# A change to a kernel

A Trainium2 kernel in raw Bass. Each change is traced through the code before it is run; then its result is given, and at the end why.

## The inputs

The reference program's inputs, by name, type and shape:

~~~text
L0_attn_x: float32 [4, 256, 256]
L0_attn_Wq: float32 [256, 256]
L0_attn_Wkv_down: float32 [64, 256]
L0_attn_Wk_up: float32 [256, 64]
L0_attn_Wv_up: float32 [256, 64]
L0_attn_Wo: float32 [256, 256]
L0_ffn_w_fc: float32 [1024, 256]
L0_ffn_w_proj: float32 [256, 1024]
~~~

## The kernel

This version passes the check below. Parts that the changes do not touch are left out, as marked.

~~~python
import concourse.bass as bass
from concourse import mybir
from contextlib import ExitStack
B, T, C, L, H, F = 4, 256, 256, 64, 16, 1024
HD = C // H
P = 128
WINDOW, SINK = 64, 4
TT_ = T // P
CC = C // P
FC = F // P
G = 4
NT = H // G
BLK = 64
VW = HD + 1
QB = 128.0
# ... lines 16 to 23 stand in the diff
    bf16, fp16 = mybir.dt.bfloat16, mybir.dt.float16
    ALU = mybir.AluOpType
# ... lines 26 to 28 left out
    with ctx:
        def sb(name, shape, dt):
            return ctx.enter_context(nc.sbuf_tensor(name, shape, dt))
        def sem(name):
            return ctx.enter_context(nc.semaphore(name))
# ... lines 34 to 37 left out
        mask1 = sb("mask1", [P, T - BLK], bf16)
        msink = sb("msink", [P, H * SINK], bf16)
        bias = sb("bias", [BIAS_ROWS, 2 * H + 1, P], bf16)
        mov = sb("mov", [BIAS_ROWS, T], bf16)
        rowlo = sb("rowlo", [P, 1], fp32)
# ... lines 43 to 49 stand in the diff
        wvu_r = sb("wvu_r", [P, CC, L], fp32)
# ... lines 51 to 78 stand in the diff
        ve1 = sb("ve1", [P, TT_], fp32)
        rs1 = sb("rs1", [P, TT_], fp32)
# ... lines 81 to 86 left out
        gx = sb("gx", [P, TT_], fp32)
        gxr = sb("gxr", [P, TT_], fp32)
# ... lines 89 to 99 stand in the diff
        KL = sb("KL", [P, NT, T], fp16)
        BDH = sb("BDH", [P, NT, P], fp16)
        BDL = sb("BDL", [P, NT, P], fp16)
        VH = sb("VH", [P, 3, H, VW], fp16)
        VL = sb("VL", [P, 3, H, VW], fp16)
        vs32 = sb("vs32", [H * SINK, H, HD], fp32)
        VSH = sb("VSH", [H * SINK, H, VW], fp16)
# ... lines 107 to 112 left out
        EH = sb("EH", [P, G, NT, T], fp16)
        EL = sb("EL", [P, G, NT, T], fp16)
        ES32 = sb("ES32", [H * SINK, T], fp32)
        ESH = sb("ESH", [H * SINK, T], fp16)
# ... lines 117 to 123 stand in the diff
        gl = sb("gl", [P, TT_, F], fp32)
        sth = sb("sth", [P, TT_, 2, 6], fp32)
# ... lines 126 to 137 left out
        ring = [ctx.enter_context(nc.psum_tensor(f"ring{i}", [P, 2, 512], fp32)) for i in range(3)]
        aux = ctx.enter_context(nc.psum_tensor("aux", [P, 512], fp32))
        acc = ctx.enter_context(nc.psum_tensor("acc", [P, 512], fp32))
        def stage(name, per):
            return sem(name), per, 0
        primed = []
        def primed_stage(name, per):
            primed.append(sem(name))
            return primed[-1], per, 1
        ld_id = sem("ld_id"); ld_const = sem("ld_const"); ld_w = [sem(f"ld_w{n}") for n in ("q", "kv", "ku", "vu", "o")]; ld_wf = sem("ld_wf"); ld_wp = sem("ld_wp")
        ld_x = stage("ld_x", 16); ld_res = stage("ld_res", 16); st_out = primed_stage("st_out", 16)
        memsets = sem("memsets")
# ... lines 150 to 162 stand in the diff
        gx_ok = stage("gx_ok", TT_); tx_ok = stage("tx_ok", TT_); a1_ok = stage("a1_ok", 1)
        pool_f = stage("pool_f", 4)
        s1 = stage("s1", 6); s1s = stage("s1s", 1); red1 = primed_stage("red1", 6); red1s = stage("red1s", 1)
# ... lines 166 to 172 stand in the diff
        xa_ok = primed_stage("xa_ok", TT_); o_ok = primed_stage("o_ok", TT_)
        DF, DB = 9, 11
        dve_f = stage("dve_f", DF); dve_b = stage("dve_b", DB)
        def wait(eng, st, b, k=None):
            s, per, start = st
            v = b * per + (per if k is None else k) + start
            if not isinstance(v, int) or v > start:
                eng.wait_ge(s, v)
        def wait_before(eng, st, b):
            wait(eng, st, b, 0)
# ... lines 183 to 187 left out
        out_v = out.rearrange("b (i p) c -> b p i c", p=P)
        USES = (
# ... lines 190 to 196 stand in the diff
        NU = len(USES)
        assert NU % 3 == 0
        AT = {(n, i): u for u, (n, i, _) in enumerate(USES)}
        def take(eng, name, i, b, back, front):
            u = AT[(name, i)]
# ... lines 202 to 232 left out
        def _(sp):
# ... lines 234 to 237 left out
            for dst, src in ((rowlo, c_rowlo), (gmask, c_gmask), (vsmask, c_vsmask), (idh, c_idh), (VSH, c_vsones),
# ... lines 239 to 241 left out
                sp.dma_start(view, src).then_inc(ld_const, 16)
            def body(b, back, front):
# ... lines 244 to 246 left out
                if back:
                    wait_before(sp, xa_ok, b)
                    sp.dma_start(xres[:], x_v[b]).then_inc(ld_res[0], 16)
# ... lines 250 to 254 left out
        def _(pool):
            for n, (dst, v) in enumerate(((neghalf, -0.5), (wsq, 0.0), (ones, 1.0), (BDH, 0.0), (BDL, 0.0),
                                          (VH, 1.0), (VL, 0.0), (VSL, 0.0))):
                nc.gpsimd.memset(dst[:], v).then_inc(memsets, 1)
            pool.wait_ge(memsets, N_SET)
# ... lines 260 to 268 stand in the diff
                wait(pool, exh, b, r + 1)
                if r == 0:
                    wait_before(pool, pv, b)
                at = (slice(None), slice(2 * gp, 2 * gp + 2), slice(2 * tp, 2 * tp + 2))
                nc.gpsimd.tensor_tensor(EL[at].rearrange("p g t q -> p g (t q)"), E32[:, r % 2],
                                        EH[at].rearrange("p g t q -> p g (t q)"), ALU.subtract).then_inc(el_ok[0], 1)
            def body(b, back, front):
                if front:
                    f = b + 1
                    wait_apart(pool, var1, f)
                    nc.gpsimd.tensor_scalar(ve1[:], mv1[:, :, 1], LN_EPS, None, ALU.add).then_inc(pool_f[0], 1)
                    wait(pool, pool_f, f, 1)
                    nc.gpsimd.tensor_tensor(rs1[:], ve1[:], neghalf[:, 0:TT_], ALU.pow).then_inc(rstd1[0], 1)
# ... lines 282 to 284 left out
                if front:
                    wait_apart(pool, gx_ok, f)
                    nc.gpsimd.tensor_scalar(ve2[:], mv2[:, :, 1], FFN_EPS, None, ALU.add).then_inc(pool_f[0], 1)
                    wait(pool, pool_f, f, 2)
                    nc.gpsimd.tensor_tensor(rs2[:], ve2[:], neghalf[:, 0:TT_], ALU.pow).then_inc(pool_f[0], 1)
                    wait(pool, pool_f, f, 3)
                    nc.gpsimd.tensor_tensor(ga1[:], rs2[:], gx[:], ALU.mult).then_inc(pool_f[0], 1)
# ... lines 292 to 296 left out
                    nc.gpsimd.tensor_scalar(a1[:], ga1[:], gam128[:, 0:1], None, ALU.mult).then_inc(a1_ok[0], 1)
                if back:
# ... lines 299 to 301 left out
                    nc.gpsimd.tensor_tensor(ESL[:], ES32[:], ESH[:], ALU.subtract).then_inc(els[0], 1)
                    for i in range(TT_):
                        wait_apart(pool, gh_ok, b, i + 1)
                        nc.gpsimd.tensor_scalar(veh[:, i:i + 1], mvh[:, i, 1:2], FFN_EPS, None, ALU.add).then_inc(pool_b[0], 1)
                        wait(pool, pool_b, b, 3 * i + 1)
                        nc.gpsimd.tensor_tensor(rsh[:, i:i + 1], veh[:, i:i + 1], neghalf[:, 0:1], ALU.pow).then_inc(pool_b[0], 1)
                        wait(pool, pool_b, b, 3 * i + 2)
                        nc.gpsimd.tensor_tensor(ga2[:, i:i + 1], rsh[:, i:i + 1], gh[:, i:i + 1], ALU.mult).then_inc(pool_b[0], 1)
# ... lines 310 to 312 left out
                        nc.gpsimd.tensor_scalar(a2[:, i:i + 1], ga2[:, i:i + 1], gam128[:, 1:2], None, ALU.mult).then_inc(a2_ok[0], 1)
            schedule(pool, body)
        @block.scalar
        def _(act):
            for n, (dst, src) in enumerate(((wq_r[:], wq.rearrange("(c p) k -> p c k", p=P)), (wkv_r[:], wkv),
                                            (wku_r[:], wku.rearrange("(c p) k -> p c k", p=P)),
# ... lines 319 to 325 stand in the diff
                rows = w.shape[0]
# ... lines 327 to 345 stand in the diff
                    for i in range(TT_):
                        wait(act, fc, b, i + 1)
# ... lines 348 to 350 left out
                        nc.scalar.activation(gl[:, i, :], ring[AT[("fc", i)] % 3][:].rearrange("p a n -> p (a n)"),
                                             ACT.Gelu, scale=a1[:, i:i + 1]).then_inc(gelu[0], 1)
                    for r in range(4):
# ... lines 354 to 358 left out
                        src = ring[AT[("p2", r)] % 3]
# ... lines 360 to 363 left out
                        nc.scalar.activation(E32[:, r % 2], src[:], ACT.Exp, scale=un[:, 0:1]).then_inc(ex[0], 1)
                        nc.scalar.activation(EH[at].rearrange("p g t q -> p g (t q)"), src[:], ACT.Exp, scale=un[:, 0:1]).then_inc(exh[0], 1)
                    wait(act, s2s, b)
                    for e in (ES32, ESH):
                        nc.scalar.activation(e[:], aux[0:H * SINK, 0:T], ACT.Exp, scale=un[0:H * SINK, 0:1]).then_inc(exs[0], 1)
# ... lines 369 to 371 left out
                if front:
                    wait(act, tr_x, f)
# ... lines 374 to 380 stand in the diff
                    if not back:
                        weights()
# ... lines 383 to 391 stand in the diff
                    nc.scalar.activation(qh[:], ring[AT[("f_q", 0)] % 3][:].rearrange("p a n -> p (a n)"), ACT.Copy).then_inc(qh_ok[0], 1)
                    wait(act, mm_k, f)
# ... lines 394 to 400 stand in the diff
                    else:
# ... lines 402 to 408 stand in the diff
                    for i in range(TT_):
                        wait(act, tr_h, b, i + 1)
                        if i == 0:
                            wait_before(act, pr, b)
                        nc.scalar.activation(t2h[:, i].rearrange("p k n -> p (k n)"), ring[AT[("t2T", i)] % 3][:].rearrange("p a n -> p (a n)"),
# ... lines 414 to 420 stand in the diff
                    nc.scalar.activation(tern[:, 1, c * C:(c + 1) * C], wpr_r[:, c // 4, (c % 4) * C:(c % 4 + 1) * C], ACT.Abs,
                                         accum_out=wsum[:, 1, c:c + 1]).then_inc(w_abs, 1)
            def weights_transposed():
                for c in range(CC):
                    act.wait_ge(w_tr, 4 + c)
                    nc.scalar.activation(fcT[:, c, :], ring[1 + c][:, 0, :].bitcast(fp16), ACT.Copy).then_inc(w_ev, 1)
            schedule(act, body)
        @block.vector
        def _(dve):
            def flat(t):
                return t.rearrange("p a n -> p (a n)")
            pro = [0]
            def did_pro(ins):
                pro[0] += 1
                ins.then_inc(dve_pro, 1)
            def settle_pro():
# ... lines 437 to 453 stand in the diff
                                        apply_absolute_value=True).then_inc(w_abs, 1)
            def weights():
                dve.wait_ge(w_tot, 1)
                did_pro(nc.vector.tensor_reduce(out=gam[:], in_=acc[:, 0:2 * FC].rearrange("p (a c) -> p a c", a=2), axis=AX.X, op=ALU.add))
                settle_pro()
                nc.vector.tensor_scalar(gam128[:], gam[:], 1.0 / (F * C * QB), None, ALU.mult).then_inc(means, 1)
# ... lines 460 to 464 left out
            def ternary(n):
# ... lines 466 to 468 left out
                nc.vector.scalar_tensor_tensor(out=tern[:, n], in0=w, scalar=thr[:, n:n + 1], in1=neg_t[:, n],
                                               op0=ALU.is_gt, op1=ALU.subtract).then_inc(w_tern, 1)
            def second_transposed():
                for j, slot in enumerate((acc, aux)):
                    dve.wait_ge(w_tr, 6 + j)
                    nc.vector.tensor_copy(prT[:, 4 * j:4 * j + 4, :], slot[:].bitcast(fp16).rearrange("p (k c) -> p k c", k=4)).then_inc(w_ev, 1)
            def body(b, back, front):
# ... lines 476 to 482 left out
                if back:
                    for r in range(6):
                        wait(dve, s1, b, r + 1)
                        src = ring[AT[("p1", r)] % 3]
# ... lines 487 to 502 left out
                    nc.vector.tensor_scalar(mhl[:, :, 0, :], mm[:], -1.0, None, ALU.mult).then_inc(m_ok[0], 1)
                    wait(dve, m_ok, b, 1)
                    nc.vector.scalar_tensor_tensor(out=mhl[:, :, 1, :], in0=mm[:], scalar=-1.0, in1=mhl[:, :, 0, :],
                                                   op0=ALU.mult, op1=ALU.subtract).then_inc(m_ok[0], 1)
                    wait(dve, mT, b)
                    wait_before(dve, s2s, b)
                    nc.vector.tensor_copy(mov[BLK:BLK + 2 * H, :], aux[BLK:BLK + 2 * H, 0:T // 2].bitcast(bf16)).then_inc(mT_ok[0], 1)
                if front:
# ... lines 511 to 520 left out
                    if back:
                        wait(dve, tr_x, b)
                    for i in range(TT_):
                        nc.vector.tensor_scalar(xn[:, i, :], xin[:, i, :], mv1[:, i, 0:1], rs1[:, i:i + 1],
                                                ALU.subtract, ALU.mult).then_inc(xn_ok[0], 1)
# ... lines 526 to 541 left out
                    did(nc.vector.reciprocal(gxr[:], gx[:]), "f")
                    settle("f")
# ... lines 544 to 549 stand in the diff
                        wait(dve, gelu, b, i + 1)
                        for j in range(2):
                            did(nc.vector.bn_stats(sth[:, i, j, :], gl[:, i, 512 * j:512 * j + 512]), "b")
                        settle("b", wait_apart)
                        did(nc.vector.bn_aggr(mvh[:, i, :], flat(sth[:, i])), "b")
                        settle("b")
                        nc.vector.tensor_scalar(nmh[:, i:i + 1], mvh[:, i, 0:1], -1.0, None, ALU.mult).then_inc(nm_ok[0], 1)
                    for i in range(TT_):
# ... lines 558 to 561 left out
                                                apply_absolute_value=True).then_inc(gh_ok[0], 1)
                        wait(dve, gh_ok, b, i + 1)
                        did(nc.vector.reciprocal(ghr[:, i:i + 1], gh[:, i:i + 1]), "b")
                        settle("b")
                        nc.vector.tensor_scalar(t2s[:, i, :], ch[:, i, :], ghr[:, i:i + 1], QB, ALU.mult, ALU.mult).then_inc(t2[0], 1)
                if back:
                    for i in range(TT_):
                        wait(dve, pv, b, i + 1)
                        o = (acc if i == 0 else aux)[:, 0:H * VW].rearrange("p (h d) -> p h d", h=H)
                        did(nc.vector.reciprocal(rden[:, i, :], o[:, :, HD]), "b")
# ... lines 572 to 585 stand in the diff
                    wait(dve, qh_ok, f)
                    if not back:
                        dve.wait_ge(ld_const, N_CONST)
                        dve.wait_ge(memsets, N_SET)
                    nc.vector.scalar_tensor_tensor(out=flat(Q), in0=qh[:], scalar=rowlo[:, 0:1],
# ... lines 591 to 598 stand in the diff
                        o = bass.AP(o.tensor, o.offset, [o.ap[0], [P + SINK, NT], [NT * SINK, G], [1, SINK]])
# ... lines 600 to 610 stand in the diff
                    nc.vector.tensor_tensor(VSL[:, :, 0:HD], vs32[:], VSH[:, :, 0:HD], ALU.subtract).then_inc(vs_ok[0], 1)
# ... lines 612 to 614 left out
                if back:
                    for i in range(TT_):
# ... lines 617 to 626 stand in the diff
                        wait(dve, pr, b, i + 1)
                        wait(dve, a2_ok, b, i + 1)
                        nc.vector.scalar_tensor_tensor(out=ob[:, i, :], in0=acc[:, i * C:(i + 1) * C], scalar=a2[:, i:i + 1],
                                                       in1=xat[:, i, :], op0=ALU.mult, op1=ALU.add).then_inc(o_ok[0], 1)
                assert not front or steps["f"] == DF, steps
# ... lines 632 to 634 left out
        def _(pe):
            def flat(t):
                return t.rearrange("p a n -> p (a n)")
# ... lines 638 to 642 left out
            last.then_inc(w_tr, 1)
            pe.wait_ge(ld_w[1], 16)
            for c in range(CC):
                nc.tensor.transpose(ring[1][:, 0, c * L:(c + 1) * L], wkv_r[:, c * P:(c + 1) * P], idf[0:L, 0:L])
            for n, w in enumerate((wku_r, wvu_r)):
                pe.wait_ge(ld_w[2 + n], 16)
# ... lines 649 to 662 stand in the diff
                nc.tensor.matmul(acc[:, 0:2 * FC], ones[:], flat(wsum), start=True, stop=True).then_inc(w_tot, 1)
            def weights():
                wait(pe, q_ok, 0)
                wait(pe, kl_ok, 0)
                pe.wait_ge(w_tern, 1)
                for c in range(CC):
# ... lines 669 to 671 left out
                    last.then_inc(w_tr, 1)
                pe.wait_ge(w_tern, 2)
                pe.wait_ge(means, 1)
                wait(pe, vs_ok, 0, 1)
                for j, slot in enumerate((acc, aux)):
# ... lines 677 to 680 left out
                    last.then_inc(w_tr, 1)
                pe.wait_ge(w_ev, N_EV + 4)
                pe.wait_ge(ld_const, N_CONST)
            def body(b, back, front):
                f = b + 1
                def slot(name, i=0):
                    return take(pe, name, i, b, back, front)
                def fc_tile(i):
                    if i == 0:
                        wait(pe, th_ok, b); wait(pe, tl_ok, b)
# ... lines 691 to 696 left out
                if back:
                    wait(pe, q_ok, b); wait(pe, kh_ok, b)
# ... lines 699 to 712 left out
                    wait(pe, vs_ok, b)
# ... lines 714 to 726 left out
                    wait(pe, mT_ok, b); wait(pe, kl_ok, b)
# ... lines 728 to 746 left out
                    nc.tensor.matmul(aux[:, 0:T], bias[:, 2 * H, :], mov[:], start=True, stop=False, skip_group_check=True)
                    for t in range(NT):
                        for K in (BDH, BDL):
                            last = nc.tensor.matmul(aux[:, 0:T], K[:, t, :], Q[:, t, :], start=False,
                                                    stop=(t == NT - 1 and K is BDL), skip_group_check=True)
                    last.then_inc(s2s[0], 1)
# ... lines 753 to 759 stand in the diff
                            nc.tensor.transpose(s[:, 0, c * T + i * P:c * T + (i + 1) * P], xn[:, i, c * P:(c + 1) * P], idf[:])
                    wait(pe, tx_ok, f)
                    for c in range(CC):
# ... lines 763 to 790 stand in the diff
                    wait(pe, exh, b)
# ... lines 792 to 798 stand in the diff
                                             start=(n == 0), stop=False, skip_group_check=True)
                        for h in range(H):
                            t, g = divmod(h, G)
                            parts = ((0, P, 0, 0),) if i == 0 else ((0, BLK, P, 1), (BLK, BLK, P + BLK, 2))
                            for p0, m, q0, v in parts:
# ... lines 804 to 820 stand in the diff
                    for i in range(TT_):
                        wait(pe, t2, b, i + 1)
                        s = slot("t2T", i)
# ... lines 824 to 826 left out
                    wait(pe, y_ok, b)
                    if front:
                        wait(pe, vs_ok, f)
# ... lines 830 to 833 left out
                    for i in range(TT_):
                        wait(pe, t2h_ok, b, i + 1)
                        wait(pe, t2l_ok, b, i + 1)
                        for k in range(FC):
                            for src in (t2h, t2l):
# ... lines 839 to 849 stand in the diff
    import numpy as np
# ... lines 851 to 875 left out
    mov[0:BLK] = np.tile(np.eye(BLK), (1, T // BLK))
# ... lines 877 to 903 left out
~~~

## The check

Each version is built for the chip and then run in the instruction-level simulator with its race detector on. The run must end, and the outputs must be finite and agree with the reference within bounds. A version can fail by a data race, a semaphore race, a deadlock, NaN or inf, wrong values, a read of memory that it has not written, or a refusal by the build. The simulator fills memory that was never written with NaN and refuses most reads of bytes that still belong to an earlier tile.

## Change 1, to the kernel above

~~~diff
--- before.py
+++ after.py
@@ -16,8 +16,9 @@
 LN_EPS, FFN_EPS = 1e-5, 1e-6
 BIAS_ROWS = BLK + 2 * H + SINK
 MASKED = -(2.0 ** 100)
-TOP = 2.0 ** 14
-LEAST = 2.0 ** -56
+NORM = 2.0 ** 8
+KV_SCALE = 2.0 ** -6
+LEAST = 2.0 ** -32
 def layer_kernel(nc, x, wq, wkv, wku, wvu, wo, wfc, wproj, c_idf, c_idh, c_idb, c_mask0, c_mask1,
                  c_msink, c_bias, c_mov, c_rowlo, c_gmask, c_vsmask, c_vsones, out):
     fp32, fp32r = mybir.dt.float32, mybir.dt.float32r
@@ -43,7 +44,7 @@
         gmask = sb("gmask", [P, G], fp32)
         vsmask = sb("vsmask", [H * SINK, H], fp32)
         ones = sb("ones", [P, P], fp32)
-        neghalf = sb("neghalf", [P, 3], fp32)
+        neghalf = sb("neghalf", [P, 5], fp32)
         wq_r = sb("wq_r", [P, CC, C], fp32)
         wkv_r = sb("wkv_r", [L, C], fp32)
         wku_r = sb("wku_r", [P, CC, L], fp32)
@@ -51,28 +52,28 @@
         wo_r = sb("wo_r", [P, CC, C], fp32)
         wfc_r = sb("wfc_r", [P, FC, C], fp32)
         wpr_r = sb("wpr_r", [P, CC, F], fp32)
-        wqT = sb("wqT", [P, CC, H, 2, HD], fp32)
-        wkvT = sb("wkvT", [P, CC, L], fp32)
-        wkT = sb("wkT", [L, H, 2, HD], fp32)
-        wvT = sb("wvT", [L, C], fp32)
-        woT = sb("woT", [P, CC, C], fp32)
+        wqT = sb("wqT", [P, 2, CC, H, 2, HD], fp16)
+        wkvT = sb("wkvT", [P, 2, CC, L], fp16)
+        wkT = sb("wkT", [L, 2, H, 2, HD], fp16)
+        wvT = sb("wvT", [L, 2, C], fp16)
+        woT = sb("woT", [P, 2, CC, C], fp16)
         neg_t = sb("neg_t", [P, 2, FC * C], fp16)
         tern = sb("tern", [P, 2, FC * C], fp16)
         fcT = sb("fcT", [P, CC, F], fp16)
         prT = sb("prT", [P, FC, C], fp16)
         wsum = sb("wsum", [P, 2, FC], fp32)
-        wsq = sb("wsq", [P, 4, 2], fp32)
-        junk = sb("junk", [P, 4, CC * C], bf16)
-        frob = sb("frob", [P, 4], fp32)
-        uvw = sb("uvw", [P, 3], fp32)
-        ruvw = sb("ruvw", [P, 3], fp32)
-        buvw = sb("buvw", [P, 3], fp32)
-        sc = sb("sc", [P, 3], fp32)
-        un = sb("un", [P, 2], fp32)
         gam = sb("gam", [P, 2], fp32)
         thr = sb("thr", [P, 2], fp32)
         nthr = sb("nthr", [P, 2], fp32)
         gam128 = sb("gam128", [P, 2], fp32)
+        wsq = sb("wsq", [P, 5, 2], fp32)
+        junk = sb("junk", [P, 5, CC * C], bf16)
+        sq = sb("sq", [P, 5], fp32)
+        rsq = sb("rsq", [P, 5], fp32)
+        root = sb("root", [P, 5], fp32)
+        sc = sb("sc", [P, 5], fp32)
+        rr = sb("rr", [P, 2], fp32)
+        un = sb("un", [P, 2], fp32)
         xin = sb("xin", [P, TT_, C], fp32)
         st1 = sb("st1", [P, TT_, 6], fp32)
         mv1 = sb("mv1", [P, TT_, 2], fp32)
@@ -89,11 +90,14 @@
         ga1 = sb("ga1", [P, TT_], fp32)
         a1 = sb("a1", [P, TT_], fp32)
         txs = sb("txs", [P, TT_, C], fp32)
-        xnT = sb("xnT", [P, CC, T], fp32)
+        xhT = sb("xhT", [P, CC, T], fp16)
+        xlT = sb("xlT", [P, CC, T], fp16)
         thT = sb("thT", [P, CC, T], fp16)
         tlT = sb("tlT", [P, CC, T], fp16)
-        latT = sb("latT", [L, T], fp32)
-        latS = sb("latS", [L, H, SINK], fp32)
+        latH = sb("latH", [L, T], fp16)
+        latL = sb("latL", [L, T], fp16)
+        latSH = sb("latSH", [L, H, SINK], fp16)
+        latSL = sb("latSL", [L, H, SINK], fp16)
         qh = sb("qh", [P, NT * T], fp16)
         Q = sb("Q", [P, NT, T], fp16)
         KH = sb("KH", [P, NT, T], fp16)
@@ -117,7 +121,8 @@
         ESL = sb("ESL", [H * SINK, T], fp16)
         rden = sb("rden", [P, TT_, H], fp32)
         y = sb("y", [P, TT_, C], fp32)
-        yT = sb("yT", [P, CC, T], fp32)
+        yhT = sb("yhT", [P, CC, T], fp16)
+        ylT = sb("ylT", [P, CC, T], fp16)
         xres = sb("xres", [P, TT_, C], fp32)
         xat = sb("xat", [P, TT_, C], fp32)
         ob = sb("ob", [P, TT_, C], fp32)
@@ -150,13 +155,13 @@
         N_SET = 8
         N_CONST = 16 * 11
         passed = sem("passed")
-        w_tr = sem("w_tr"); w_ev = sem("w_ev"); w_sq = sem("w_sq"); w_sqtot = sem("w_sqtot"); bounds = sem("bounds"); roots = sem("roots"); scales = sem("scales"); undo = sem("undo"); w_abs = sem("w_abs"); w_tot = sem("w_tot"); w_tern = sem("w_tern")
+        w_tr = sem("w_tr"); w_ev = sem("w_ev"); w_sq = sem("w_sq"); w_lo = sem("w_lo"); w_sqtot = sem("w_sqtot"); bounds = sem("bounds"); roots = sem("roots"); scales = sem("scales"); undo = sem("undo"); w_abs = sem("w_abs"); w_tot = sem("w_tot"); w_tern = sem("w_tern")
         dve_pro = sem("dve_pro"); means = sem("means")
         pool_pro = sem("pool_pro")
         tr_x = stage("tr_x", 1); mm_lat = stage("mm_lat", 1); mm_q = stage("mm_q", 1)
         mm_k = stage("mm_k", 1); mm_v = stage("mm_v", 1); mm_vs = stage("mm_vs", 1)
-        xnT_ok = stage("xnT_ok", 1); th_ok = stage("th_ok", 1); tl_ok = stage("tl_ok", 1)
-        lat_ok = stage("lat_ok", 2); qh_ok = stage("qh_ok", 1); q_ok = stage("q_ok", 1)
+        xh_ok = stage("xh_ok", 1); xl_ok = stage("xl_ok", 1); th_ok = stage("th_ok", 1); tl_ok = stage("tl_ok", 1)
+        lath_ok = stage("lath_ok", 2); latl_ok = stage("latl_ok", 2); qh_ok = stage("qh_ok", 1); q_ok = stage("q_ok", 1)
         kh_ok = stage("kh_ok", 1); kl_ok = stage("kl_ok", 1); bd_ok = stage("bd_ok", 2)
         vh_ok = stage("vh_ok", 1); v_ok = stage("v_ok", 1); vs_ok = stage("vs_ok", 3)
         var1 = stage("var1", TT_); rstd1 = stage("rstd1", 1); xn_ok = stage("xn_ok", TT_)
@@ -166,7 +171,7 @@
         m_ok = stage("m_ok", 2); mT = primed_stage("mT", 1); mT_ok = stage("mT_ok", 1)
         s2 = stage("s2", 4); s2s = primed_stage("s2s", 1); ex = primed_stage("ex", 4); exh = stage("exh", 4); el_ok = primed_stage("el_ok", 4); exs = stage("exs", 2); els = stage("els", 1)
         pv = primed_stage("pv", TT_); y_ok = stage("y_ok", TT_); tr_y = primed_stage("tr_y", 1)
-        yT_ok = stage("yT_ok", 1); mm_wo = primed_stage("mm_wo", 1)
+        yh_ok = stage("yh_ok", 1); yl_ok = stage("yl_ok", 1); mm_wo = primed_stage("mm_wo", 1)
         fc = stage("fc", TT_); gelu = primed_stage("gelu", TT_); nm_ok = stage("nm_ok", TT_); ch_ok = stage("ch_ok", TT_); t2 = primed_stage("t2", TT_); gh_ok = stage("gh_ok", TT_)
         tr_h = stage("tr_h", TT_); t2h_ok = stage("t2h_ok", TT_); t2l_ok = primed_stage("t2l_ok", TT_)
         pr = primed_stage("pr", TT_); a2_ok = primed_stage("a2_ok", TT_); pool_b = stage("pool_b", 6)
@@ -190,7 +195,7 @@
             [("p1", r, [(red1, r + 1)]) for r in range(6)]
             + [("fc", i, [(gelu, i + 1)]) for i in range(TT_)]
             + [("p2", r, [(exh, r + 1)]) for r in range(4)]
-            + [("f_tr", 0, [(xnT_ok, 1), (th_ok, 1), (tl_ok, 1)]), ("f_q", 0, [(q_ok, 1)]),
+            + [("f_tr", 0, [(xl_ok, 1), (tl_ok, 1)]), ("f_q", 0, [(q_ok, 1)]),
                ("f_k", 0, [(kl_ok, 1)]), ("f_v", 0, [(v_ok, 1)])]
             + [("t2T", i, [(t2l_ok, i + 1)]) for i in range(TT_)]
         )
@@ -260,9 +265,9 @@
             for s in primed:
                 pool.sem_inc(s, 1)
             pool.wait_ge(bounds, 1)
-            nc.gpsimd.tensor_tensor(ruvw[:], uvw[:], neghalf[:], ALU.pow).then_inc(pool_pro, 1)
+            nc.gpsimd.tensor_tensor(rsq[:], sq[:], neghalf[:], ALU.pow).then_inc(pool_pro, 1)
             pool.wait_ge(pool_pro, 1)
-            nc.gpsimd.tensor_tensor(buvw[:], uvw[:], ruvw[:], ALU.mult).then_inc(roots, 1)
+            nc.gpsimd.tensor_tensor(root[:], sq[:], rsq[:], ALU.mult).then_inc(roots, 1)
             def low_half(b, r):
                 gp, tp = divmod(r, 2)
                 wait(pool, ex, b, r + 1)
@@ -319,7 +324,7 @@
                                             (wvu_r[:], wvu.rearrange("(c p) k -> p c k", p=P)),
                                             (wo_r[:], wo.rearrange("(c p) k -> p c k", p=P)))):
                 act.dma_start(dst, src).then_inc(ld_w[n], 16)
-            for n, w in enumerate((wq_r, wkv_r, wku_r, wvu_r)):
+            for n, w in enumerate((wq_r, wkv_r, wku_r, wvu_r, wo_r)):
                 act.wait_ge(ld_w[n], 16)
                 if n == 0:
                     act.wait_ge(memsets, N_SET)
@@ -327,19 +332,17 @@
                 flat = w[:].rearrange("p a k -> p (a k)") if len(w.shape) == 3 else w[:]
                 nc.scalar.activation(junk[0:rows, n, 0:flat.shape[1]], flat, ACT.Square, accum_out=wsq[0:rows, n, 0:1]).then_inc(w_sq, 1)
             act.wait_ge(w_tr, 1)
-            act.wait_ge(scales, 2)
+            act.wait_ge(scales, 1)
             for c in range(CC):
-                for d in range(2):
-                    nc.scalar.activation(wqT[:, c, :, d, :], ring[0][:, c, 0:C].rearrange("p (h e) -> p h e", h=H),
-                                         ACT.Copy, scale=sc[:, 0:1]).then_inc(w_ev, 1)
+                nc.scalar.activation(wqT[:, 0, c, :, :, :], ring[0][:, c, 0:C].rearrange("p (h e) -> p h e", h=H).unsqueeze(2).to_broadcast([P, H, 2, HD]),
+                                     ACT.Copy, scale=sc[:, 0:1]).then_inc(w_ev, 1)
             act.wait_ge(w_tr, 2)
-            nc.scalar.activation(wkvT[:], ring[1][:, 0, 0:CC * L].rearrange("p (c l) -> p c l", c=CC), ACT.Copy).then_inc(w_ev, 1)
-            for d in range(2):
-                nc.scalar.activation(wkT[:, :, d, :], ring[1][0:L, 1, 0:C].rearrange("p (h e) -> p h e", h=H),
-                                     ACT.Copy, scale=sc[0:L, 1:2]).then_inc(w_ev, 1)
-            nc.scalar.activation(wvT[:], ring[1][0:L, 1, C:2 * C], ACT.Copy, scale=sc[0:L, 2:3]).then_inc(w_ev, 1)
+            nc.scalar.activation(wkvT[:, 0], ring[1][:, 0, 0:CC * L].rearrange("p (c l) -> p c l", c=CC), ACT.Copy, scale=sc[:, 1:2]).then_inc(w_ev, 1)
+            nc.scalar.activation(wkT[:, 0], ring[1][0:L, 1, 0:C].rearrange("p (h e) -> p h e", h=H).unsqueeze(2).to_broadcast([L, H, 2, HD]),
+                                 ACT.Copy, scale=sc[0:L, 2:3]).then_inc(w_ev, 1)
+            nc.scalar.activation(wvT[:, 0], ring[1][0:L, 1, C:2 * C], ACT.Copy, scale=sc[0:L, 3:4]).then_inc(w_ev, 1)
             act.wait_ge(w_tr, 3)
-            nc.scalar.activation(woT[:], ring[2][:, :, 0:C], ACT.Copy).then_inc(w_ev, 1)
+            nc.scalar.activation(woT[:, 0], ring[2][:, :, 0:C], ACT.Copy, scale=sc[:, 4:5]).then_inc(w_ev, 1)
             def body(b, back, front):
                 f = b + 1
                 if back:
@@ -374,7 +377,7 @@
                     src = ring[AT[("f_tr", 0)] % 3]
                     if back:
                         wait(act, mm_q, b)
-                    nc.scalar.activation(xnT[:], src[:, 0, :].rearrange("p (c t) -> p c t", c=CC), ACT.Copy).then_inc(xnT_ok[0], 1)
+                    nc.scalar.activation(xhT[:], src[:, 0, :].rearrange("p (c t) -> p c t", c=CC), ACT.Copy).then_inc(xh_ok[0], 1)
                     if back:
                         wait(act, fc, b)
                     nc.scalar.activation(thT[:], src[:, 1, :].rearrange("p (c t) -> p c t", c=CC), ACT.Copy).then_inc(th_ok[0], 1)
@@ -383,9 +386,9 @@
                     wait(act, mm_lat, f)
                     if back:
                         wait(act, mm_vs, b)
-                    nc.scalar.activation(latT[:], aux[0:L, 0:T], ACT.Copy).then_inc(lat_ok[0], 1)
-                    nc.scalar.activation(latS[:], aux[0:L, 0:SINK].unsqueeze(1).to_broadcast([L, H, SINK]),
-                                         ACT.Copy).then_inc(lat_ok[0], 1)
+                    nc.scalar.activation(latH[:], aux[0:L, 0:T], ACT.Copy).then_inc(lath_ok[0], 1)
+                    nc.scalar.activation(latSH[:], aux[0:L, 0:SINK].unsqueeze(1).to_broadcast([L, H, SINK]),
+                                         ACT.Copy).then_inc(lath_ok[0], 1)
                     wait(act, mm_q, f)
                     if back:
                         wait(act, q_ok, b)
@@ -394,7 +397,7 @@
                     if back:
                         wait(act, s2s, b)
                     nc.scalar.activation(KH[:].rearrange("p t n -> p (t n)"), ring[AT[("f_k", 0)] % 3][:].rearrange("p a n -> p (a n)"),
-                                         ACT.Copy).then_inc(kh_ok[0], 1)
+                                         ACT.Copy, scale=KV_SCALE).then_inc(kh_ok[0], 1)
                     wait(act, mm_v, f)
                     if back:
                         wait(act, pv, b)
@@ -402,7 +405,7 @@
                         act.wait_ge(memsets, N_SET)
                     slot = ring[AT[("f_v", 0)] % 3]
                     nc.scalar.activation(VH[:, :, :, 0:HD], slot[:].rearrange("p a n -> p (a n)")[:, 0:3 * C]
-                                         .rearrange("p (j h d) -> p j h d", j=3, h=H), ACT.Copy).then_inc(vh_ok[0], 1)
+                                         .rearrange("p (j h d) -> p j h d", j=3, h=H), ACT.Copy, scale=KV_SCALE).then_inc(vh_ok[0], 1)
                     if not back:
                         weights_transposed()
                 if back:
@@ -414,7 +417,7 @@
                                              ACT.Copy).then_inc(t2h_ok[0], 1)
                     wait(act, tr_y, b)
                     wait_before(act, mm_wo, b)
-                    nc.scalar.activation(yT[:], aux[:].rearrange("p (c t) -> p c t", c=CC), ACT.Copy).then_inc(yT_ok[0], 1)
+                    nc.scalar.activation(yhT[:], aux[:].rearrange("p (c t) -> p c t", c=CC), ACT.Copy).then_inc(yh_ok[0], 1)
             def weights():
                 act.wait_ge(ld_wp, 16)
                 for c in range(FC):
@@ -437,17 +440,26 @@
                 dve.wait_ge(dve_pro, pro[0])
             def scale_factors():
                 dve.wait_ge(w_sqtot, 1)
-                did_pro(nc.vector.tensor_copy(frob[:], acc[:, 0:8].rearrange("p (a c) -> p a c", a=4)[:, :, 0]))
+                nc.vector.tensor_scalar(sq[:], acc[:, 0:10].rearrange("p (a c) -> p a c", a=5)[:, :, 0], LEAST, None, ALU.max).then_inc(bounds, 1)
+                dve.wait_ge(roots, 1)
+                nc.vector.tensor_scalar(sc[:], rsq[:], NORM, None, ALU.mult).then_inc(scales, 1)
+                did_pro(nc.vector.tensor_scalar(rr[:, 0:1], root[:, 0:1], root[:, 2:3], 1.0 / (NORM ** 2 * HD ** 0.5), ALU.mult, ALU.mult))
+                did_pro(nc.vector.tensor_scalar(rr[:, 1:2], root[:, 4:5], root[:, 3:4], NORM ** -2, ALU.mult, ALU.mult))
                 settle_pro()
-                did_pro(nc.vector.tensor_scalar(uvw[:, 0:1], frob[:, 0:1], float(C) / HD, LEAST, ALU.mult, ALU.max))
-                did_pro(nc.vector.tensor_scalar(uvw[:, 1:3], frob[:, 2:4], frob[:, 1:2], float(C), ALU.mult, ALU.mult))
-                settle_pro()
-                nc.vector.tensor_scalar(uvw[:, 1:3], uvw[:, 1:3], LEAST, None, ALU.max).then_inc(bounds, 1)
-                dve.wait_ge(roots, 1)
-                nc.vector.tensor_scalar(sc[:, 0:1], ruvw[:, 0:1], TOP / HD ** 0.5, None, ALU.mult).then_inc(scales, 1)
-                nc.vector.tensor_scalar(sc[:, 1:3], ruvw[:, 1:3], TOP, None, ALU.mult).then_inc(scales, 1)
-                nc.vector.tensor_scalar(un[:, 0:1], buvw[:, 0:1], buvw[:, 1:2], TOP ** -2, ALU.mult, ALU.mult).then_inc(undo, 1)
-                nc.vector.tensor_scalar(un[:, 1:2], buvw[:, 2:3], 1.0 / TOP, None, ALU.mult).then_inc(undo, 1)
+                nc.vector.tensor_scalar(un[:], rr[:], root[:, 1:2], 1.0 / (NORM * KV_SCALE), ALU.mult, ALU.mult).then_inc(undo, 1)
+            def weight_low_halves():
+                def low(ev, k, lo, src, hi):
+                    dve.wait_ge(w_ev, ev)
+                    nc.vector.scalar_tensor_tensor(out=lo, in0=src, scalar=sc[0:src.shape[0], k:k + 1], in1=hi,
+                                                   op0=ALU.mult, op1=ALU.subtract).then_inc(w_lo, 1)
+                for c in range(CC):
+                    for d in range(2):
+                        low(1 + c, 0, wqT[:, 1, c, :, d, :], ring[0][:, c, 0:C].rearrange("p (h e) -> p h e", h=H), wqT[:, 0, c, :, d, :])
+                low(3, 1, wkvT[:, 1], ring[1][:, 0, 0:CC * L].rearrange("p (c l) -> p c l", c=CC), wkvT[:, 0])
+                for d in range(2):
+                    low(4, 2, wkT[:, 1, :, d, :], ring[1][0:L, 1, 0:C].rearrange("p (h e) -> p h e", h=H), wkT[:, 0, :, d, :])
+                low(5, 3, wvT[:, 1], ring[1][0:L, 1, C:2 * C], wvT[:, 0])
+                low(6, 4, woT[:, 1], ring[2][:, :, 0:C], woT[:, 0])
             def weight_sums():
                 dve.wait_ge(ld_wf, 16)
                 nc.vector.tensor_reduce(out=wsum[:, 0, :], in_=wfc_r[:], axis=AX.X, op=ALU.add,
@@ -544,6 +556,7 @@
                     for i in range(TT_):
                         nc.vector.tensor_scalar(txs[:, i, :], cx[:, i, :], gxr[:, i:i + 1], QB, ALU.mult, ALU.mult).then_inc(tx_ok[0], 1)
                     if not back:
+                        weight_low_halves()
                         weight_sums()
                 if back:
                     for i in range(TT_):
@@ -572,14 +585,19 @@
                         settle("b")
                         if i == 0:
                             wait_before(dve, tr_y, b)
-                        nc.vector.scalar_tensor_tensor(out=y[:, i, :].rearrange("p (h d) -> p h d", h=H), in0=o[:, :, 0:HD], scalar=un[:, 1:2],
-                                                       in1=rden[:, i, :].unsqueeze(2).to_broadcast([P, H, HD]),
-                                                       op0=ALU.mult, op1=ALU.mult).then_inc(y_ok[0], 1)
+                        nc.vector.tensor_tensor(y[:, i, :].rearrange("p (h d) -> p h d", h=H), o[:, :, 0:HD],
+                                                rden[:, i, :].unsqueeze(2).to_broadcast([P, H, HD]), ALU.mult).then_inc(y_ok[0], 1)
                 if front:
                     wait(dve, tr_x, f)
                     src = ring[AT[("f_tr", 0)] % 3]
+                    wait(dve, xh_ok, f)
+                    nc.vector.tensor_tensor(xlT[:], src[:, 0, :].rearrange("p (c t) -> p c t", c=CC), xhT[:], ALU.subtract).then_inc(xl_ok[0], 1)
                     wait(dve, th_ok, f)
                     nc.vector.tensor_tensor(tlT[:], src[:, 1, :].rearrange("p (c t) -> p c t", c=CC), thT[:], ALU.subtract).then_inc(tl_ok[0], 1)
+                    wait(dve, mm_lat, f)
+                    wait(dve, lath_ok, f)
+                    nc.vector.tensor_tensor(latL[:], aux[0:L, 0:T], latH[:], ALU.subtract).then_inc(latl_ok[0], 1)
+                    nc.vector.tensor_tensor(latSL[:], aux[0:L, 0:SINK].unsqueeze(1).to_broadcast([L, H, SINK]), latSH[:], ALU.subtract).then_inc(latl_ok[0], 1)
                     if not back:
                         weights()
                         ternary(0)
@@ -591,8 +609,8 @@
                                                    in1=ring[AT[("f_q", 0)] % 3][:].rearrange("p a n -> p (a n)"),
                                                    op0=ALU.mult, op1=ALU.add).then_inc(q_ok[0], 1)
                     wait(dve, kh_ok, f)
-                    nc.vector.tensor_tensor(flat(KL), ring[AT[("f_k", 0)] % 3][:].rearrange("p a n -> p (a n)"),
-                                            flat(KH), ALU.subtract).then_inc(kl_ok[0], 1)
+                    nc.vector.scalar_tensor_tensor(out=flat(KL), in0=ring[AT[("f_k", 0)] % 3][:].rearrange("p a n -> p (a n)"), scalar=KV_SCALE,
+                                                   in1=flat(KH), op0=ALU.mult, op1=ALU.subtract).then_inc(kl_ok[0], 1)
                     wait(dve, kl_ok, f)
                     for d, s in ((BDH, KH), (BDL, KL)):
                         o = flat(d).rearrange("p (t n) -> p t n", t=NT)
@@ -600,11 +618,12 @@
                         nc.vector.tensor_tensor(o, s[:, :, 0:SINK].unsqueeze(2).to_broadcast([P, NT, G, SINK]),
                                                 gmask[:].unsqueeze(1).unsqueeze(3).to_broadcast([P, NT, G, SINK]), ALU.mult).then_inc(bd_ok[0], 1)
                     wait(dve, vh_ok, f)
-                    nc.vector.tensor_tensor(VL[:, :, :, 0:HD], ring[AT[("f_v", 0)] % 3][:].rearrange("p a n -> p (a n)")[:, 0:3 * C]
-                                            .rearrange("p (j h d) -> p j h d", j=3, h=H), VH[:, :, :, 0:HD], ALU.subtract).then_inc(v_ok[0], 1)
+                    nc.vector.scalar_tensor_tensor(out=VL[:, :, :, 0:HD], in0=ring[AT[("f_v", 0)] % 3][:].rearrange("p a n -> p (a n)")[:, 0:3 * C]
+                                                   .rearrange("p (j h d) -> p j h d", j=3, h=H), scalar=KV_SCALE, in1=VH[:, :, :, 0:HD],
+                                                   op0=ALU.mult, op1=ALU.subtract).then_inc(v_ok[0], 1)
                     wait(dve, mm_vs, f)
-                    nc.vector.tensor_tensor(vs32[:], aux[0:H * SINK, 0:C].rearrange("p (h d) -> p h d", h=H),
-                                            vsmask[:].unsqueeze(2).to_broadcast([H * SINK, H, HD]), ALU.mult).then_inc(vs_ok[0], 1)
+                    nc.vector.scalar_tensor_tensor(out=vs32[:], in0=aux[0:H * SINK, 0:C].rearrange("p (h d) -> p h d", h=H), scalar=KV_SCALE,
+                                                   in1=vsmask[:].unsqueeze(2).to_broadcast([H * SINK, H, HD]), op0=ALU.mult, op1=ALU.mult).then_inc(vs_ok[0], 1)
                     wait(dve, vs_ok, f, 1)
                     nc.vector.tensor_copy(VSH[:, :, 0:HD], vs32[:]).then_inc(vs_ok[0], 1)
                     wait(dve, vs_ok, f, 2)
@@ -617,10 +636,14 @@
                         wait(dve, t2h_ok, b, i + 1)
                         nc.vector.tensor_tensor(t2l[:, i].rearrange("p k n -> p (k n)"), ring[AT[("t2T", i)] % 3][:].rearrange("p a n -> p (a n)"),
                                                 t2h[:, i].rearrange("p k n -> p (k n)"), ALU.subtract).then_inc(t2l_ok[0], 1)
+                    wait(dve, yh_ok, b)
+                    wait_before(dve, mm_wo, b)
+                    nc.vector.tensor_tensor(ylT[:], aux[:].rearrange("p (c t) -> p c t", c=CC), yhT[:], ALU.subtract).then_inc(yl_ok[0], 1)
                     wait(dve, mm_wo, b)
                     wait(dve, ld_res, b)
                     for i in range(TT_):
-                        nc.vector.tensor_tensor(xat[:, i, :], aux[:, i * C:(i + 1) * C], xres[:, i, :], ALU.add).then_inc(xa_ok[0], 1)
+                        nc.vector.scalar_tensor_tensor(out=xat[:, i, :], in0=aux[:, i * C:(i + 1) * C], scalar=un[:, 1:2],
+                                                       in1=xres[:, i, :], op0=ALU.mult, op1=ALU.add).then_inc(xa_ok[0], 1)
                     wait(dve, xa_ok, b)
                     wait_before(dve, st_out, b)
                     for i in range(TT_):
@@ -649,14 +672,15 @@
                 for r in range(CC):
                     last = nc.tensor.transpose(ring[1][0:L, 1, n * C + r * P:n * C + (r + 1) * P], w[:, r, :], idf[:])
             last.then_inc(w_tr, 1)
-            pe.wait_ge(w_sq, 4)
-            nc.tensor.matmul(acc[:, 0:8], ones[:], flat(wsq), start=True, stop=True).then_inc(w_sqtot, 1)
             pe.wait_ge(ld_w[4], 16)
             for c in range(CC):
                 for r in range(CC):
                     last = nc.tensor.transpose(ring[2][:, c, r * P:(r + 1) * P], wo_r[:, r, c * P:(c + 1) * P], idf[:])
             last.then_inc(w_tr, 1)
-            N_EV = 4 + 1 + 2 + 1 + 1
+            pe.wait_ge(w_sq, 5)
+            nc.tensor.matmul(acc[:, 0:10], ones[:], flat(wsq), start=True, stop=True).then_inc(w_sqtot, 1)
+            N_EV, N_LO = 6, 9
+            HALVES = ((0, 0), (0, 1), (1, 0))
             def weight_totals():
                 pe.wait_ge(w_abs, 1 + FC)
                 pe.wait_ge(bounds, 1)
@@ -753,7 +777,7 @@
                 if front:
                     s = slot("f_tr")
                     if not back:
-                        pe.wait_ge(w_ev, N_EV)
+                        pe.wait_ge(w_lo, N_LO)
                     wait(pe, xn_ok, f)
                     for c in range(CC):
                         for i in range(TT_):
@@ -763,28 +787,30 @@
                         for i in range(TT_):
                             last = nc.tensor.transpose(s[:, 1, c * T + i * P:c * T + (i + 1) * P], txs[:, i, c * P:(c + 1) * P], idf[:])
                     last.then_inc(tr_x[0], 1)
+                def q_products():
+                    s = slot("f_q")
+                    for t in range(NT):
+                        for n, (x_half, w_half) in enumerate(HALVES):
+                            for c in range(CC):
+                                last = nc.tensor.matmul(s[:, t // 2, (t % 2) * T:(t % 2 + 1) * T],
+                                                        wqT[:, w_half, c, G * t:G * t + G].rearrange("p h d e -> p (h d e)"), (xhT, xlT)[x_half][:, c, :],
+                                                        start=(n == 0 and c == 0), stop=(n == 2 and c == CC - 1), skip_group_check=True)
+                                if (t, n, c) != (NT - 1, 2, CC - 1):
+                                    yield
+                    last.then_inc(mm_q[0], 1)
                 if front:
-                    wait(pe, xnT_ok, f)
+                    wait(pe, xh_ok, f)
+                    wait(pe, xl_ok, f)
                     if back:
                         wait(pe, exs, b)
-                    for c in range(CC):
-                        last = nc.tensor.matmul(aux[0:L, 0:T], wkvT[:, c, :], xnT[:, c, :], start=(c == 0), stop=(c == CC - 1))
+                    for n, (x_half, w_half) in enumerate(HALVES):
+                        for c in range(CC):
+                            last = nc.tensor.matmul(aux[0:L, 0:T], wkvT[:, w_half, c, :], (xhT, xlT)[x_half][:, c, :],
+                                                    start=(n == 0 and c == 0), stop=(n == 2 and c == CC - 1))
                     last.then_inc(mm_lat[0], 1)
                     if not back:
                         weight_totals()
-                    s = slot("f_q")
-                    for t in range(NT):
-                        for c in range(CC):
-                            last = nc.tensor.matmul(s[:, t // 2, (t % 2) * T:(t % 2 + 1) * T],
-                                                    wqT[:, c, G * t:G * t + G].rearrange("p h d e -> p (h d e)"), xnT[:, c, :],
-                                                    start=(c == 0), stop=(c == CC - 1), skip_group_check=True)
-                    last.then_inc(mm_q[0], 1)
-                    wait(pe, lat_ok, f)
-                    s = slot("f_k")
-                    for t in range(NT):
-                        last = nc.tensor.matmul(s[:, t // 2, (t % 2) * T:(t % 2 + 1) * T],
-                                                wkT[:, G * t:G * t + G].rearrange("p h d e -> p (h d e)"), latT[:], start=True, stop=True)
-                    last.then_inc(mm_k[0], 1)
+                q_steps = q_products() if front else iter(())
                 if back:
                     wait(pe, exs, b)
                     wait(pe, els, b)
@@ -792,7 +818,7 @@
                     wait(pe, el_ok, b)
                     wait_before(pe, o_ok, b)
                     if front:
-                        wait(pe, lat_ok, f)
+                        wait(pe, latl_ok, f)
                     for i, o in ((0, acc), (1, aux)):
                         for n, (e, v) in enumerate(((ESH, VSH), (ESH, VSL), (ESL, VSH))):
                             nc.tensor.matmul(o[:, 0:H * VW], e[:, i * P:(i + 1) * P], v[:].rearrange("p h d -> p (h d)"),
@@ -804,17 +830,35 @@
                                 for e, w in ((EH, VH), (EH, VL), (EL, VH)):
                                     last = nc.tensor.matmul(o[p0:p0 + m, h * VW:(h + 1) * VW], e[:, g, t, q0:q0 + m], w[:, v, h, :],
                                                             start=False, stop=True, skip_group_check=True)
+                            if h % 2:
+                                next(q_steps, None)
+                                if i == 1 or h % 4 == 3:
+                                    next(q_steps, None)
                         last.then_inc(pv[0], 1)
+                for _ in q_steps:
+                    pass
                 if front:
+                    wait(pe, lath_ok, f)
+                    wait(pe, latl_ok, f)
+                    s = slot("f_k")
+                    for t in range(NT):
+                        for n, (l_half, w_half) in enumerate(HALVES):
+                            last = nc.tensor.matmul(s[:, t // 2, (t % 2) * T:(t % 2 + 1) * T],
+                                                    wkT[:, w_half, G * t:G * t + G].rearrange("p h d e -> p (h d e)"), (latH, latL)[l_half][:],
+                                                    start=(n == 0), stop=(n == 2), skip_group_check=True)
+                    last.then_inc(mm_k[0], 1)
                     if back:
                         wait(pe, y_ok, b)
                     s = slot("f_v")
                     for j in range(3):
-                        last = nc.tensor.matmul(s[:, j // 2, (j % 2) * C:(j % 2 + 1) * C], latT[:, BLK * j:BLK * j + P],
-                                                wvT[:], start=True, stop=True)
+                        for n, (l_half, w_half) in enumerate(HALVES):
+                            last = nc.tensor.matmul(s[:, j // 2, (j % 2) * C:(j % 2 + 1) * C], (latH, latL)[l_half][:, BLK * j:BLK * j + P],
+                                                    wvT[:, w_half], start=(n == 0), stop=(n == 2), skip_group_check=True)
                     last.then_inc(mm_v[0], 1)
-                    nc.tensor.matmul(aux[0:H * SINK, 0:C], latS[:].rearrange("p h s -> p (h s)"), wvT[:],
-                                     start=True, stop=True).then_inc(mm_vs[0], 1)
+                    for n, (l_half, w_half) in enumerate(HALVES):
+                        last = nc.tensor.matmul(aux[0:H * SINK, 0:C], (latSH, latSL)[l_half][:].rearrange("p h s -> p (h s)"), wvT[:, w_half],
+                                                start=(n == 0), stop=(n == 2))
+                    last.then_inc(mm_vs[0], 1)
                 if not back:
                     weights()
                 if back:
@@ -839,11 +883,13 @@
                                 last = nc.tensor.matmul(acc[:, i * C:(i + 1) * C], src[:, i, k, :], prT[:, k, :],
                                                         start=(k == 0 and src is t2h), stop=(k == FC - 1 and src is t2l), skip_group_check=True)
                         last.then_inc(pr[0], 1)
-                    wait(pe, yT_ok, b)
-                    for i in range(TT_):
-                        for c in range(CC):
-                            last = nc.tensor.matmul(aux[:, i * C:(i + 1) * C], yT[:, c, i * P:(i + 1) * P], woT[:, c, :],
-                                                    start=(c == 0), stop=(c == CC - 1), skip_group_check=True)
+                    wait(pe, yh_ok, b)
+                    wait(pe, yl_ok, b)
+                    for i in range(TT_):
+                        for n, (y_half, w_half) in enumerate(HALVES):
+                            for c in range(CC):
+                                last = nc.tensor.matmul(aux[:, i * C:(i + 1) * C], (yhT, ylT)[y_half][:, c, i * P:(i + 1) * P], woT[:, w_half, c, :],
+                                                        start=(n == 0 and c == 0), stop=(n == 2 and c == CC - 1), skip_group_check=True)
                     last.then_inc(mm_wo[0], 1)
             schedule(pe, body)
 def shape_constants():
~~~

### Trace

1. The hunks in order.
 - Constants: `TOP` goes; `NORM`, `KV_SCALE` and a new `LEAST` come in.
 - Tiles: fp16 halves `wqT`…`woT`, `xhT/xlT`, `latH/latL`, `latSH/latSL`, `yhT/ylT`; `wsq`, `junk`, `sq`, `rsq`, `root`, `sc` get five columns; `neghalf` is widened to 5.
 - Semaphores: `w_lo`, `xh_ok/xl_ok`, `lath_ok/latl_ok`, `yh_ok/yl_ok`. `USES` for `f_tr` now waits on `xl_ok` and `tl_ok`.
 - Pool: `pow` and `mult` over five columns.
 - ACT: a fifth `Square`; scaled high halves of the weights from ring[0..2]; `xhT`, `latH`, `latSH`, `yhT`; `KV_SCALE` on `KH` and `VH`.
 - DVE: new `scale_factors`, `weight_low_halves`, `xlT`, `latL`, `latSL`, `ylT`; `y` and `xat` rescaled.
 - PE: `w_sq` total moved after the `wo` transposes; three-product matmuls; Q products turned into a generator mixed into PV; K products moved after PV.

2. Weight totals. ACT raises `w_sq` five times, one for each entry of the loop over `wq_r … wo_r`, and PE has `pe.wait_ge(w_sq, 5)`. The matmul reads `flat(wsq)`, 5*2 = 10 columns, and writes `acc[:, 0:10]`. Rows of `wsq` above 64 for `wkv_r` come from the Pool memset of the whole tile. The DVE reads column 0 of each pair, giving [P, 5], and `neghalf[:]` is [P, 5]. Shapes agree. `bounds`, `roots` and `scales` each rise once and are waited on for 1. The chain w_sqtot, bounds, roots, scales has no loop, because ACT raises all five `w_sq` before it waits for `scales`.

3. Counts of the weight halves. ACT raises `w_ev` 2 + 1 + 1 + 1 + 1 = 6, which is `N_EV`. The DVE raises `w_lo` 4 + 1 + 2 + 1 + 1 = 9, which is `N_LO`. PE's `pe.wait_ge(w_lo, N_LO)` stands before the f_tr transposes overwrite ring[0], and the ninth low half has itself waited for `w_ev` 6. So both readers of the rings are done before reuse.

4. Can ACT and the DVE be in one PSUM bank during the low halves? For `c` = 0 the DVE waits w_ev 1 and reads ring[0] bank 0 while ACT goes on to bank 1; that is clean. `low(4, 2, ...)` waits for w_ev 4 and reads `ring[1][0:L, 1, 0:C]`. ACT's fifth evacuation reads `ring[1][0:L, 1, C:2 * C]`, which is the same 512-column bank and the same partitions 0 to 63, and it raises w_ev only to 5. No printed line puts that read before or after the DVE's. The Trainium skill's PSUM page counts a ScalarE read against a VectorE read in one bank and quadrant as a collision. This is possible only if the timings meet: the DVE reaches this call after the whole LN work, whose position against ACT rests on omitted lines. It remains a possible fault.

5. The Q generator. NT = 4, three halves, CC = 2 gives 24 matmuls and 23 yields. The PV loop calls `next` 8 + 4 = 12 times for i = 0 and 16 times for i = 1, so 28 in all. The generator ends on the 24th call and raises `mm_q` there; `next(q_steps, None)` tolerates the rest. The slot for f_q is use 13, ring[1], whose previous use is p2 r = 2, released by `exh`, already waited on by PE. Interleaving with `acc` and `aux` touches other banks, and each Q group is complete before the next `start` in its bank.

6. Now the first body, front only (b = -1, f = 0). PE transposes into f_tr and raises `tr_x`, then has `wait(pe, xh_ok, f)` and `wait(pe, xl_ok, f)`. ACT writes `xhT` after `tr_x`. The DVE has no `back` part, so it goes from `weight_sums()` to `wait(dve, tr_x, f)`, then `xh_ok`, then `xlT`. `xl_ok` reaches 1 and PE issues the latent product. ACT writes `latH` and `latSH`, `lath_ok` = 2, and the DVE writes `latL` and `latSL`. This passes through.

7. Next a body with both parts, b = 0, f = 1. Is the order of the DVE still compatible with that of PE? The DVE's order in the printed text is: `if back:` with `wait(dve, pv, b, i + 1)` and `y` for both i, and only afterwards `if front:` with `wait(dve, tr_x, f)`, `wait(dve, xh_ok, f)` and the `xlT` subtract that raises `xl_ok`.

8. PE's order in the same body is: f_tr transposes, `wait(pe, xh_ok, f)`, `wait(pe, xl_ok, f)`, the `aux[0:L, 0:T]` products, then `if back:` with the PV matmuls whose last one does `then_inc(pv[0], 1)`. PV stands after the wait on `xl_ok`.

9. Values. `xl_ok` is `stage("xl_ok", 1)`, start 0, so PE waits for 1*1 + 1 = 2. The single earlier increment came from f = 0, so it stands at 1. `pv` is primed, start 1, per 2, so the DVE's first wait is 0*2 + 1 + 1 = 2. Only the priming increment has arrived, so it stands at 1. PE needs the DVE's second `xl_ok`, which sits behind the DVE's wait on `pv`; that needs PE's PV matmuls, which sit behind PE's wait. No other printed line raises either semaphore.

10. Could the cycle have existed earlier in another form? The removed line was `wait(pe, xnT_ok, f)`, raised by ACT alone, and ACT does not wait for that body's `pv` before it. The DVE's `tlT` was needed by PE only through the f_v slot, taken after PV. So the new wait is what closes the loop. The added `wait(pe, latl_ok, f)` before the PV matmuls closes a second loop of the same kind, since `latL` also follows the DVE's `pv` waits.

11. Does the combined body occur at all? B is 4, f is b + 1, and the code has many branches such as `if back:` inside `if front:`; `schedule` itself is left out, but these branches exist only for bodies carrying both parts. The interleaved `next` calls likewise presume them.

12. Remaining places, briefly. `ylT` waits `yh_ok`, reads `aux` after ACT, and PE waits `yl_ok` before overwriting `aux`. `xat` reads `aux` after `mm_wo`. `KL`, `VL` and `vs32` take one PSUM input each, which is legal for the DVE.

13. Weighing. The bank meeting of step 4 is possible and depends on timing. The cycle of steps 7 to 9 holds on every schedule as soon as one body carries both a back and a front part. The forecast is a hang, with PE at `xl_ok` and the DVE at `pv`.

Verdict before the run: it deadlocks (chance of passing: 3 in 100).

### Result

The version failed with a data race.

~~~text
PsumBankConflict: PSUM bank conflict (core 0): DVE READ(ring1) and the earlier Activation READ(ring1) both use PSUM bank 3, partitions 0-31, and nothing orders them: the earlier instruction is Activation instruction #15 and engine DVE is only synchronized with Activation instructions through #14.
Prior Instruction I-313 : ACT Activation out=[dt.float16@wvT_set:[[512, 64], [1, 256]]] in=[dt.float32@ring1_set+768:[[1024, 64], [1, 256]], 0, dt.float32@sc_set+3:[[5, 64], [1, 1]], 0] func=ActivationFunctionType.Copy  update:S[w_ev]++1
Current Instruction I-513 : DVE TensorScalarPtr wait:S[w_ev]>=4 out=[dt.float16@wkT_set+512:[[1024, 64], [32, 16], [1, 16]]] in=[dt.float32@ring1_set+512:[[1024, 64], [1, 256]], dt.float32@sc_set+2:[[5, 64], [1, 1]], dt.float16@wkT_set:[[1024, 64], [32, 16], [1, 16]]] op0=AluOpType.mult reverse0=False op1=AluOpType.subtract reverse1=False apply_transpose=False is_tensor_scalar_addr=False is_scalar_tensor_tensor=True is_tensor_tensor_scan=False negate_second_output=False  update:S[w_lo]++1
~~~

## Trying a fix

Step 4 found this fault: I-513, `low(4, 2, ...)`, waits only for `w_ev` 4, while I-313, ACT's fifth evacuation, reads the same ring1 bank; the wait must be 5. Steps 7 to 10 give a second fault, mended too: `xlT` and `latL` must precede `pv`.

~~~diff
--- before.py
+++ after.py
@@ -458,5 +458,5 @@
                 low(3, 1, wkvT[:, 1], ring[1][:, 0, 0:CC * L].rearrange("p (c l) -> p c l", c=CC), wkvT[:, 0])
                 for d in range(2):
-                    low(4, 2, wkT[:, 1, :, d, :], ring[1][0:L, 1, 0:C].rearrange("p (h e) -> p h e", h=H), wkT[:, 0, :, d, :])
+                    low(5, 2, wkT[:, 1, :, d, :], ring[1][0:L, 1, 0:C].rearrange("p (h e) -> p h e", h=H), wkT[:, 0, :, d, :])
                 low(5, 3, wvT[:, 1], ring[1][0:L, 1, C:2 * C], wvT[:, 0])
                 low(6, 4, woT[:, 1], ring[2][:, :, 0:C], woT[:, 0])
@@ -578,4 +578,13 @@
                         settle("b")
                         nc.vector.tensor_scalar(t2s[:, i, :], ch[:, i, :], ghr[:, i:i + 1], QB, ALU.mult, ALU.mult).then_inc(t2[0], 1)
+                if front:
+                    wait(dve, tr_x, f)
+                    src = ring[AT[("f_tr", 0)] % 3]
+                    wait(dve, xh_ok, f)
+                    nc.vector.tensor_tensor(xlT[:], src[:, 0, :].rearrange("p (c t) -> p c t", c=CC), xhT[:], ALU.subtract).then_inc(xl_ok[0], 1)
+                    wait(dve, mm_lat, f)
+                    wait(dve, lath_ok, f)
+                    nc.vector.tensor_tensor(latL[:], aux[0:L, 0:T], latH[:], ALU.subtract).then_inc(latl_ok[0], 1)
+                    nc.vector.tensor_tensor(latSL[:], aux[0:L, 0:SINK].unsqueeze(1).to_broadcast([L, H, SINK]), latSH[:], ALU.subtract).then_inc(latl_ok[0], 1)
                 if back:
                     for i in range(TT_):
@@ -591,12 +600,6 @@
                     wait(dve, tr_x, f)
                     src = ring[AT[("f_tr", 0)] % 3]
-                    wait(dve, xh_ok, f)
-                    nc.vector.tensor_tensor(xlT[:], src[:, 0, :].rearrange("p (c t) -> p c t", c=CC), xhT[:], ALU.subtract).then_inc(xl_ok[0], 1)
                     wait(dve, th_ok, f)
                     nc.vector.tensor_tensor(tlT[:], src[:, 1, :].rearrange("p (c t) -> p c t", c=CC), thT[:], ALU.subtract).then_inc(tl_ok[0], 1)
-                    wait(dve, mm_lat, f)
-                    wait(dve, lath_ok, f)
-                    nc.vector.tensor_tensor(latL[:], aux[0:L, 0:T], latH[:], ALU.subtract).then_inc(latl_ok[0], 1)
-                    nc.vector.tensor_tensor(latSL[:], aux[0:L, 0:SINK].unsqueeze(1).to_broadcast([L, H, SINK]), latSH[:], ALU.subtract).then_inc(latl_ok[0], 1)
                     if not back:
                         weights()
~~~

`w_ev` 5 puts both ACT reads of that bank before the DVE's; ACT's sixth uses ring2. The low halves now precede the `pv` wait and follow `t2s`, so PE's waits on `xl_ok` and `latl_ok` are met before PV. No count changes. The remaining risk is an omitted ACT or Pool line that needs a later DVE step, or a further fault so far hidden; this is judged the smaller chance. Chance of passing: 77 in 100.

The patched version passed the check.

The pass confirms the patch as a whole; no run tested the hunks for the deadlock alone, and the patched version was not run on a chip. It cures the fault. "the wait must be 5" is too strict: 5 is the least count that orders the reads. The `wkT` low halves now wait for one more ACT copy; `y` had to follow `latL` and `latSL` in any case, since PE waits for `latl_ok` before PV.

## Why change 1 failed

The PSUM page of the Trainium skill counts a ScalarE read against a VectorE read in one bank and quadrant as a collision, disjoint columns included. In the kernel before the change only ACT evacuated the transposed weights from this bank. On a chip, the page reports error status and wrong data where such reads overlap; whether they overlap here was not run.

The second rule: work that one engine needs before it can raise a semaphore to some count must not stand behind another engine's wait for that count. Before the change, PE waited ahead of PV for `xnT_ok` and `lat_ok`, both raised by ACT alone; the change put the DVE's `xl_ok` and `latl_ok` there as well.

The trace in hindsight. Step 4 found the exact pair but called it "possible only if the timings meet". That is no test for this checker, which asks whether a wait orders the two accesses; step 4 had itself found no printed line that did. Step 6 then let the front-only body pass, following the DVE from `weight_sums()`, the call right after the one that failed. Step 13 ranked by certainty on a schedule and missed which comes first: `weight_low_halves()` runs under `if not back:`, in the front-only body, before any body that has both parts.

The loop of steps 7 to 9 follows from the printed order of a body with both parts, yet the failing run stopped earlier, so the hang was not seen. The patched version lacks it: `xlT`, `latL` and `latSL` stand before the DVE's `pv` wait, so `xl_ok` and `latl_ok` of a body no longer depend on that body's `pv`.

Step 10 overstated one point: `fc_tile` also has `wait(pe, tl_ok, b)`, besides the slot release.

To carry over. When a second engine begins to access a PSUM bank that another engine accesses in several instructions, check that each of those in the same bank and quadrant is ordered before or after the new access, not only the one that yields its own columns. Where a checker judges order, rank an unordered pair by where it stands in the program, not by likely timing.
